# A change to a kernel

A Trainium2 kernel in Tile for eight cores. Each change is traced through the code before it is run; then its result is given, and at the end why.

## The inputs

From the reference program:

~~~python
kernel_name = 'mk_conv_preact_d1_conv_nchw512_d28a3c'
_drawn_inputs = setup_float32
def setup_float32(seed: int = 0):
    np.random.seed(seed)
    _w = jnp.asarray
    def _rec_inputs():
        import jax
        import jax.numpy as jnp
        _gk = jax.random.key(0)
        x = -0.0002928 + 1 * jax.random.normal(jax.random.fold_in(_gk, 1), (4, 512, 64, 32), jnp.float32)
        return x
    x = _rec_inputs()
    def _L0_conv_setup():
        import jax, jax.numpy as jnp
        import numpy as np
        HEADS = 8
        EPS = 1e-05
        def _layernorm(x, gamma, beta):
            mu = jnp.mean(x, axis=-1, keepdims=True)
            var = jnp.var(x, axis=-1, keepdims=True)
            return (x - mu) * jax.lax.rsqrt(var + EPS) * gamma + beta
        key = jax.random.key(0)
        ks = jax.random.split(key, 4)
        dim = 512
        x = jax.random.normal(ks[0], (4, dim, 64, 32), dtype=jnp.float32)
        w_qkv = jax.random.normal(ks[1], (dim, 3 * dim), dtype=jnp.float32) * dim ** (-0.5)
        b_qkv = jnp.zeros((3 * dim,), jnp.float32)
        w_out = jax.random.normal(ks[2], (dim, dim), dtype=jnp.float32) * dim ** (-0.5)
        b_out = jnp.zeros((dim,), jnp.float32)
        gamma1 = jnp.ones((dim,), jnp.float32)
        beta1 = jnp.zeros((dim,), jnp.float32)
        gamma2 = jnp.ones((dim,), jnp.float32)
        beta2 = jnp.zeros((dim,), jnp.float32)
        return {'x': x, 'w_qkv': w_qkv, 'b_qkv': b_qkv, 'w_out': w_out, 'b_out': b_out, 'gamma1': gamma1, 'beta1': beta1, 'gamma2': gamma2, 'beta2': beta2}
    _L0_conv_all = _L0_conv_setup()
    _L0_conv_in = {k: v for k, v in _L0_conv_all.items() if k in ('w_qkv', 'b_qkv', 'w_out', 'b_out', 'gamma1', 'beta1', 'gamma2', 'beta2', )}
    del _L0_conv_all
    return {
        "x": x,
        "L0_conv_w_qkv": _L0_conv_in["w_qkv"],
        "L0_conv_b_qkv": _L0_conv_in["b_qkv"],
        "L0_conv_w_out": _L0_conv_in["w_out"],
        "L0_conv_b_out": _L0_conv_in["b_out"],
        "L0_conv_gamma1": _L0_conv_in["gamma1"],
        "L0_conv_beta1": _L0_conv_in["beta1"],
        "L0_conv_gamma2": _L0_conv_in["gamma2"],
        "L0_conv_beta2": _L0_conv_in["beta2"],
    }
def setup_float32(seed=0):
    import zlib
    import numpy as np
    out = dict(_drawn_inputs(seed))
    spreads = {'L0_conv_b_qkv': (0.0, 0.1),
     'L0_conv_b_out': (0.0, 0.1),
     'L0_conv_gamma1': (1.0, 0.2),
     'L0_conv_beta1': (0.0, 0.1),
     'L0_conv_gamma2': (1.0, 0.2),
     'L0_conv_beta2': (0.0, 0.1)}
    factors = {}
    for name, (base, spread) in spreads.items():
        noise = np.random.default_rng([zlib.crc32(name.encode()), seed]).standard_normal(out[name].shape)
        drawn = base * np.exp(spread * noise) if base else spread * noise
        out[name] = jnp.asarray(drawn.astype(out[name].dtype))
    for name, factor in factors.items():
        out[name] = (out[name] * factor).astype(out[name].dtype)
    return out
def setup_inputs():
    return {k: jnp.asarray(v).astype(jnp.bfloat16) for k, v in setup_float32(0).items()}
~~~

## The kernel

This version passes the check below. Lines that stand in the diff are not repeated here, as marked.

~~~python
from concourse import bass, mybir
from concourse.masks import make_identity
from concourse.replica_groups import get_cc_xor_peer_info
F32 = mybir.dt.float32
BF16 = mybir.dt.bfloat16
ACT = mybir.ActivationFunctionType
OP = mybir.AluOpType
ENG = mybir.EngineType
# ... lines 9 to 20 stand in the diff
    return {"x": (("core_a", "core_b"), None, "hbm", None)}
def kernel(tc, ins, outs):
    nc = tc.nc
    out = outs[0]
    x_d = ins["x"][0].rearrange("c f t -> c (f t)")
    out_d = out.rearrange("b (t p) f w -> b p t (f w)", p=128)
# ... lines 27 to 54 stand in the diff
        stat_r = cp.tile([128, CT, 2], F32, name="stat_r")
# ... lines 56 to 67 stand in the diff
                for arm in tc.SwitchCoreId([ENG.Pool], n=128):
                    peer = get_cc_xor_peer_info(arm.logical, 1)
                    n = peer.peer_dma_mask.bit_count()
# ... lines 71 to 88 stand in the diff
                                    pattern=[[-16, 8], [0, 16]], channel_multiplier=1)
            nc.gpsimd.affine_select(out=gmat[:], in_=gmat[:], compare_op=OP.is_ge, fill=0.0, base=15,
# ... lines 91 to 314 stand in the diff
~~~

## The check

Each version is built for the chip and then run in the instruction-level simulator with its race detector on. The run must end, and the outputs must be finite and agree with the reference within bounds. A version can fail by a data race, a semaphore race, a deadlock, NaN or inf, wrong values, a read of memory that it has not written, or a refusal by the build. The simulator fills memory that was never written with NaN and refuses most reads of bytes that still belong to an earlier tile. Tile gives a tile its slot at its first write; tiles of one tag take their slots in the order in which the code first writes them, while other ready work may be reordered; a deadlock over slots is found when the kernel is built.

## Change 1, to the kernel above

~~~diff
--- before.py
+++ after.py
@@ -9,12 +9,13 @@
 C = 512
 CT = 4
 TOK = 1024
-H = 8
 DH = 64
 NP = 4
 KT = 8
-QC = 256
-NQC = 4
+NL = 4
+LW = TOK // NL
+CHUNKS = [(0, 256), (256, 256), (512, 256), (768, 128), (896, 128)]
+NC_ = len(CHUNKS)
 GROUPS = [list(range(8))]
 SCALE = DH ** -0.5
 def input_shard_spec():
@@ -27,28 +28,29 @@
     with (
         tc.tile_pool(name="const", bufs=1) as cp,
         tc.tile_pool(name="work", bufs=2) as wp,
-        tc.tile_pool(name="pt", bufs=5) as ptp,
+        tc.tile_pool(name="pt", bufs=12) as ptp,
         tc.tile_pool(name="sc", bufs=3, space=bass.MemoryType.PSUM) as scp,
         tc.tile_pool(name="acc", bufs=1, space=bass.MemoryType.PSUM) as accp,
         tc.tile_pool(name="tmp", bufs=1, space=bass.MemoryType.PSUM) as tmpp,
     ):
         x_sb = cp.tile([128, CT, TOK], BF16, name="x_sb")
         xh = cp.tile([128, CT, TOK], BF16, name="xh")
-        res = cp.tile([128, CT, TOK], BF16, name="res")
+        res = x_sb
         wraw = cp.tile([128, CT, 3 * C], BF16, name="wraw")
         wg = cp.tile([128, CT, 3 * C], BF16, name="wg")
         woraw = cp.tile([128, CT, C], BF16, name="woraw")
-        wo = wraw[:, :, 0:C]
+        spare = wraw[:].rearrange("p t f -> p (t f)")
+        wo = spare[:, 0:CT * C].rearrange("p (t f) -> p t f", t=CT)
         vecs = cp.tile([28, 128], BF16, name="vecs")
         vt = cp.tile([128, 28], F32, name="vt")
         vtb = cp.tile([128, 28], BF16, name="vtb")
         bvb = cp.tile([128, C], BF16, name="bvb")
         vbias = cp.tile([128, C], BF16, name="vbias")
-        b1bc = cp.tile([128, CT, 128], BF16, name="b1bc")
         qb = cp.tile([128, NP], F32, name="qb")
         cvec = cp.tile([128, CT], F32, name="cvec")
         ident = cp.tile([128, 128], BF16, name="ident")
-        ones = cp.tile([128, 128], BF16, name="ones")
+        ones = cp.tile([128, 512], BF16, name="ones")
+        onec = cp.tile([128, 128], BF16, name="onec")
         gmat = cp.tile([128, 128], F32, name="gmat")
         eps = cp.tile([128, 1], F32, name="eps")
         stat = cp.tile([128, CT, 2], F32, name="stat")
@@ -56,12 +58,13 @@
         ks = [[cp.tile([128, TOK], BF16, name=f"k{s}_{p}") for p in range(NP)] for s in "or"]
         vs = [[cp.tile([128, KT, 2, DH + 1], BF16, name=f"v{s}_{p}") for p in range(NP)] for s in "or"]
         qs = [cp.tile([128, TOK], BF16, name=f"q_{p}") for p in range(NP)]
-        fin = [cp.tile([128, CT, QC], BF16, name=f"fin{i}") for i in range(NQC)]
-        allf = [cp.tile([128, 8, CT, QC], BF16, name=f"allf{i}") for i in range(NQC)]
+        o_sb = [spare[:, 2048 + 4 * q0:2048 + 4 * (q0 + w)].rearrange("p (i f) -> p i f", f=C) for q0, w in CHUNKS]
+        fin = [cp.tile([128, CT, w], BF16, name=f"fin{i}") for i, (_, w) in enumerate(CHUNKS)]
+        allf = [cp.tile([128, 7, CT, w], BF16, name=f"allf{i}") for i, (_, w) in enumerate(CHUNKS)]
         shared = [stat_r[:]] + [t[:] for t in ks[1]] + [t[:] for t in vs[1]] + [t[:] for t in allf]
         nc.scalar.preload_act_table_set("natural_log_exp_and_others")
-        with tc.collective(replica_groups=GROUPS, sems=1 + 2 * NP + NQC, shared_outs=shared) as cc:
-            s_stat, *rest = cc.sems
+        with tc.collective(replica_groups=GROUPS, sems=2 + 2 * NP + NC_, shared_outs=shared) as cc:
+            s_stat, s_k0b, *rest = cc.sems
             s_k, s_v, s_o = rest[:NP], rest[NP:2 * NP], rest[2 * NP:]
             def to_sibling(dst, src, sem):
                 n = 0
@@ -71,18 +74,37 @@
                     cc.remote_dma(dst, src, remote_sem=sem, pid=peer.peer_pid,
                                   routing_id=peer.peer_routing_id, dma_engine_mask=peer.peer_dma_mask)
                 cc.wait_inc(sem, n, acquire=[dst])
-            for t in range(CT):
-                nc.sync.dma_start(out=x_sb[:, t, :], in_=x_d[128 * t:128 * (t + 1), :])
-            for i, n in enumerate(("gamma1", "beta1", "gamma2", "beta2", "b_out")):
+            def to_rank0(ci):
+                q0, w = CHUNKS[ci]
+                for arm in tc.SwitchCoreId([ENG.Pool, ENG.SP], n=128):
+                    r = arm.logical % 8
+                    base = arm.logical - r
+                    if r:
+                        peer = get_cc_xor_peer_info(arm.logical, r)
+                        cc.remote_dma(allf[ci][:, r - 1], fin[ci][:], remote_sem=s_o[ci], pid=peer.peer_pid,
+                                      routing_id=peer.peer_routing_id, dma_engine_mask=peer.peer_dma_mask)
+                    else:
+                        n = sum(get_cc_xor_peer_info(base + i, i).peer_dma_mask.bit_count() for i in range(1, 8))
+                        nc.sync.dma_start(out=out_d[0, :, :, q0:q0 + w], in_=fin[ci][:])
+                        cc.wait_inc(s_o[ci], n, acquire=[allf[ci][:]])
+                        for i in range(1, 8):
+                            off = TOK * (i % 2) + q0
+                            nc.sync.dma_start(out=out_d[i // 2, :, :, off:off + w], in_=allf[ci][:, i - 1])
+            for eng, t in ((nc.sync, 0), (nc.scalar, 3), (nc.sync, 1), (nc.scalar, 2)):
+                eng.dma_start(out=x_sb[:, t, :], in_=x_d[128 * t:128 * (t + 1), :])
+            wq_d = ins["L0_conv_w_qkv"].rearrange("(t p) f -> p t f", p=128)
+            for i, n in ((0, "gamma1"), (1, "beta1")):
                 nc.scalar.dma_start(out=vecs[4 * i:4 * i + 4, :], in_=ins["L0_conv_" + n].rearrange("(t p) -> t p", p=128))
             nc.scalar.dma_start(out=vecs[20:24, :], in_=ins["L0_conv_b_qkv"][0:C].rearrange("(t p) -> t p", p=128))
-            nc.vector.memset(ones[:], 1.0)
-            nc.vector.memset(eps[:], 1e-5)
-            wq_d = ins["L0_conv_w_qkv"].rearrange("(t p) f -> p t f", p=128)
             for j in (1, 0, 2):
                 nc.sync.dma_start(out=wraw[:, :, C * j:C * (j + 1)], in_=wq_d[:, :, C * j:C * (j + 1)])
+            for i, n in ((2, "gamma2"), (3, "beta2"), (4, "b_out")):
+                nc.sync.dma_start(out=vecs[4 * i:4 * i + 4, :], in_=ins["L0_conv_" + n].rearrange("(t p) -> t p", p=128))
+            nc.sync.dma_start(out=bvb[:], in_=ins["L0_conv_b_qkv"][2 * C:3 * C].unsqueeze(0).partition_broadcast(128))
             nc.sync.dma_start(out=woraw[:], in_=ins["L0_conv_w_out"].rearrange("(t p) f -> p t f", p=128))
-            nc.sync.dma_start(out=bvb[:], in_=ins["L0_conv_b_qkv"][2 * C:3 * C].unsqueeze(0).partition_broadcast(128))
+            nc.vector.memset(ones[:], 1.0)
+            nc.vector.memset(onec[:], 1.0 / C)
+            nc.vector.memset(eps[:], 1e-5)
             make_identity(nc, ident[:])
             nc.gpsimd.memset(gmat[:], 1.0 / 32.0)
             nc.gpsimd.affine_select(out=gmat[:], in_=gmat[:], compare_op=OP.is_ge, fill=0.0, base=0,
@@ -91,224 +113,303 @@
                                     pattern=[[16, 8], [0, 16]], channel_multiplier=-1)
             for p in range(NP):
                 nc.gpsimd.memset(vs[0][p][:, :, :, DH:DH + 1], 1.0)
-            pv = tmpp.tile([128, 28], BF16, name="tmp")
-            nc.tensor.transpose(pv[:, 0:24], vecs[0:24, :], ident[0:24, 0:24])
-            nc.vector.tensor_copy(vtb[:, 0:24], pv[:, 0:24])
-            nc.vector.tensor_copy(vt[:, 0:24], vtb[:, 0:24])
             gam1, bet1, gam2, bet2, bo, bq = (vt[:, 4 * i:4 * i + 4] for i in range(6))
             bet1b, bet2b = vtb[:, 4:8], vtb[:, 12:16]
-            for t in range(CT):
-                bs = wp.tile([128, 2, 6], F32, name="bs", bufs=4)
-                for j in range(2):
-                    nc.vector.bn_stats(bs[:, j, :], x_sb[:, t, 512 * j:512 * (j + 1)])
-                nc.vector.bn_aggr(stat[:, t, :], bs[:])
-            msq = wp.tile([128, CT], F32, name="msq")
-            nc.vector.tensor_tensor(msq[:], stat[:, :, 0], stat[:, :, 0], OP.mult)
-            nc.vector.tensor_tensor(stat[:, :, 1], stat[:, :, 1], msq[:], OP.add)
-            to_sibling(stat_r[:], stat[:], s_stat)
-            ssum = wp.tile([128, CT, 2], F32, name="ssum")
-            nc.vector.tensor_tensor(ssum[:], stat[:], stat_r[:], OP.add)
-            gp = tmpp.tile([128, CT, 2], F32, name="tmp")
-            nc.tensor.matmul(gp[:].rearrange("p a b -> p (a b)"), gmat[:], ssum[:].rearrange("p a b -> p (a b)"), start=True, stop=True)
-            gs = wp.tile([128, CT, 2], F32, name="gs")
-            nc.vector.tensor_copy(gs[:], gp[:])
-            gv = wp.tile([128, CT], F32, name="gv")
-            nc.vector.tensor_tensor(gv[:], gs[:, :, 0], gs[:, :, 0], OP.mult)
-            nc.vector.tensor_tensor(gv[:], gs[:, :, 1], gv[:], OP.subtract)
-            ga = cp.tile([128, CT], F32, name="ga")
-            gd = cp.tile([128, CT], F32, name="gd")
-            nc.scalar.activation(ga[:], gv[:], ACT.Ln, bias=eps[:])
-            nc.scalar.activation(ga[:], ga[:], ACT.Exp, scale=-0.5)
-            nc.vector.scalar_tensor_tensor(gd[:], gs[:, :, 0], -1.0, ga[:], OP.mult, OP.mult)
-            for j in (1, 0):
+            def tmp_ps(shape=(128, 512), dt=F32):
+                return tmpp.tile(list(shape), dt, name="tmp")
+            def scale_w(j, p0, p1, eng):
                 for t in range(CT):
-                    nc.gpsimd.tensor_scalar(wg[:, t, C * j:C * (j + 1)], wraw[:, t, C * j:C * (j + 1)], gam1[:, t:t + 1], None, OP.mult)
-            for t in range(CT):
-                nc.scalar.activation(wg[:, t, 2 * C:3 * C], wraw[:, t, 2 * C:3 * C], ACT.Copy, scale=gam1[:, t:t + 1])
-            for t in range(CT):
-                nc.scalar.activation(b1bc[:, t, :], ones[:], ACT.Copy, scale=bet1[:, t:t + 1])
-            bp = scp.tile([128, 1024], F32, name="sc")
-            for m in range(NP):
-                for t in range(CT):
-                    nc.tensor.matmul(bp[:, m:m + 1], wraw[:, t, 128 * m:128 * (m + 1)], bet1b[:, t:t + 1], start=t == 0, stop=t == CT - 1)
-            for t in range(CT):
-                nc.tensor.matmul(bp[:, 512:1024], b1bc[:, t, :], wraw[:, t, 2 * C:3 * C], start=t == 0, stop=t == CT - 1)
-            nc.vector.tensor_tensor(qb[:], bp[:, 0:NP], bq, OP.add)
-            nc.vector.tensor_tensor(vbias[:], bp[:, 512:1024], bvb[:], OP.add)
-            for j in range(2):
-                cs = slice(512 * j, 512 * (j + 1))
-                gt = wp.tile([128, CT, 512], BF16, name="gt", bufs=1)
-                for t in range(CT):
-                    nc.vector.tensor_scalar(gt[:, t, :], x_sb[:, t, cs], ga[:, t:t + 1], gd[:, t:t + 1], OP.mult, OP.add)
-                st = scp.tile([128, 1024], F32, name="sc")
-                for t in range(CT):
-                    g2 = wp.tile([128, 512], BF16, name="g2", bufs=2)
-                    nc.vector.tensor_tensor(g2[:], gt[:, t, :], gt[:, t, :], OP.mult)
-                    nc.tensor.matmul(st[:, 0:512], ones[:], gt[:, t, :], start=t == 0, stop=t == CT - 1)
-                    nc.tensor.matmul(st[:, 512:1024], ones[:], g2[:], start=t == 0, stop=t == CT - 1)
-                mu = wp.tile([128, 512], BF16, name="mu")
-                m2 = wp.tile([128, 512], F32, name="m2", bufs=1)
-                rr = wp.tile([128, 512], BF16, name="rr")
-                nc.scalar.activation(mu[:], st[:, 0:512], ACT.Copy, scale=1.0 / C)
-                nc.scalar.activation(m2[:], st[:, 0:512], ACT.Square, scale=1.0 / C)
-                nc.vector.scalar_tensor_tensor(m2[:], st[:, 512:1024], 1.0 / C, m2[:], OP.mult, OP.subtract)
-                nc.scalar.activation(m2[:], m2[:], ACT.Ln, bias=eps[:])
-                nc.scalar.activation(rr[:], m2[:], ACT.Exp, scale=-0.5)
-                for t in range(CT):
-                    xc = wp.tile([128, 512], BF16, name="xc", bufs=2)
-                    nc.vector.tensor_tensor(xc[:], gt[:, t, :], mu[:], OP.subtract)
-                    nc.vector.tensor_tensor(xh[:, t, cs], xc[:], rr[:], OP.mult)
-            def k_piece(p, j, ps):
-                for t in range(CT):
-                    nc.tensor.matmul(ps, wg[:, t, C + 128 * p:C + 128 * (p + 1)], xh[:, t, 512 * j:512 * (j + 1)], start=t == 0, stop=t == CT - 1)
-                nc.vector.tensor_copy(ks[0][p][:, 512 * j:512 * (j + 1)], ps)
-                if j == 1:
-                    to_sibling(ks[1][p][:], ks[0][p][:], s_k[p])
-            def q_piece(p, j, ps):
-                for t in range(CT):
-                    nc.tensor.matmul(ps, wg[:, t, 128 * p:128 * (p + 1)], xh[:, t, 512 * j:512 * (j + 1)], start=t == 0, stop=t == CT - 1)
-                nc.vector.tensor_scalar(qs[p][:, 512 * j:512 * (j + 1)], ps, qb[:, p:p + 1], None, OP.add)
-            def v_piece(p, j, ps):
-                for i in range(4):
-                    tt = 4 * j + i
-                    for t in range(CT):
-                        nc.tensor.matmul(ps[:, 128 * i:128 * (i + 1)], xh[:, t, 128 * tt:128 * (tt + 1)],
-                                         wg[:, t, 2 * C + 128 * p:2 * C + 128 * (p + 1)], start=t == 0, stop=t == CT - 1)
-                psv = ps.rearrange("p (i d) -> p i d", i=4)
-                for hh in range(2):
-                    vb = vbias[:, 128 * p + 64 * hh:128 * p + 64 * hh + 64].unsqueeze(1).to_broadcast([128, 4, 64])
-                    nc.vector.tensor_tensor(vs[0][p][:, 4 * j:4 * j + 4, hh, 0:DH], psv[:, :, 64 * hh:64 * hh + 64], vb, OP.add)
-                if j == 1:
-                    to_sibling(vs[1][p][:], vs[0][p][:], s_v[p])
-            def tmp_ps():
-                return tmpp.tile([128, 512], F32, name="tmp")[:]
-            s0 = scp.tile([128, 1024], F32, name="sc")
-            k_piece(0, 0, s0[:, 0:512])
-            q_piece(0, 0, s0[:, 512:1024])
-            s1 = scp.tile([128, 1024], F32, name="sc")
-            k_piece(0, 1, s1[:, 0:512])
-            v_piece(0, 0, s1[:, 512:1024])
-            v_piece(0, 1, tmp_ps())
-            o_sb = {}
-            def finish_chunk(qc):
-                osb = o_sb[qc]
-                on = wp.tile([128, 2, C], BF16, name="on")
-                onT = wp.tile([128, CT, QC], BF16, name="onT")
-                def ln2():
-                    mv = wp.tile([128, 2, 2], F32, name="mv")
+                    cs = slice(C * j + 128 * p0, C * j + 128 * p1)
+                    if eng is nc.scalar:
+                        nc.scalar.activation(wg[:, t, cs], wraw[:, t, cs], ACT.Copy, scale=gam1[:, t:t + 1])
+                    else:
+                        eng.tensor_scalar(wg[:, t, cs], wraw[:, t, cs], gam1[:, t:t + 1], None, OP.mult)
+            def warm(n):
+                ps = tmp_ps()
+                for _ in range(n):
+                    nc.tensor.matmul(ps[:], ones[:, 0:128], ones[:], start=True, stop=True)
+            with tc.manual_schedule(engines={ENG.PE, ENG.Activation}):
+                for t in range(3):
+                    bs = wp.tile([128, 2, 6], F32, name="bs", bufs=3)
+                    for j in range(2):
+                        nc.vector.bn_stats(bs[:, j, :], x_sb[:, t, 512 * j:512 * (j + 1)])
+                    nc.vector.bn_aggr(stat[:, t, :], bs[:])
+                junk = xh[:, 0, :]
+                nc.scalar.activation(junk, x_sb[:, 3, :], ACT.Copy, scale=1.0 / TOK, accum_out=stat[:, 3, 0:1])
+                nc.scalar.activation(junk, x_sb[:, 3, :], ACT.Square, scale=1.0 / 32.0, accum_out=stat[:, 3, 1:2])
+                msq = wp.tile([128, 3], F32, name="msq", bufs=1)
+                nc.vector.tensor_tensor(msq[:], stat[:, 0:3, 0], stat[:, 0:3, 0], OP.mult)
+                nc.vector.tensor_tensor(stat[:, 0:3, 1], stat[:, 0:3, 1], msq[:], OP.add)
+                to_sibling(stat_r[:], stat[:], s_stat)
+                def put_vecs(a, b):
+                    pv = tmp_ps((128, 28), BF16)
+                    nc.tensor.transpose(pv[:, 0:b], vecs[0:b, :], ident[0:b, 0:b])
+                    nc.vector.tensor_copy(vtb[:, a:b], pv[:, a:b])
+                    nc.vector.tensor_copy(vt[:, a:b], vtb[:, a:b])
+                pv8 = tmp_ps((128, 28), BF16)
+                nc.tensor.transpose(pv8[:, 0:8], vecs[0:8, :], ident[0:8, 0:8])
+                nc.vector.tensor_copy(vtb[:, 0:8], pv8[:, 0:8])
+                nc.vector.tensor_copy(vt[:, 0:8], vtb[:, 0:8])
+                warm(8)
+                scale_w(1, 0, 1, nc.scalar)
+                scale_w(0, 0, 1, nc.scalar)
+                warm(8)
+                ssum = wp.tile([128, CT, 2], F32, name="ssum", bufs=1)
+                nc.vector.tensor_tensor(ssum[:], stat[:], stat_r[:], OP.add)
+                gp = tmp_ps((128, CT, 2))
+                nc.tensor.matmul(gp[:].rearrange("p a b -> p (a b)"), gmat[:], ssum[:].rearrange("p a b -> p (a b)"), start=True, stop=True)
+                gs = wp.tile([128, CT, 2], F32, name="gs", bufs=1)
+                nc.vector.tensor_copy(gs[:], gp[:])
+                gv = wp.tile([128, CT], F32, name="gv", bufs=1)
+                nc.vector.tensor_tensor(gv[:], gs[:, :, 0], gs[:, :, 0], OP.mult)
+                nc.vector.tensor_tensor(gv[:], gs[:, :, 1], gv[:], OP.subtract)
+                ga = cp.tile([128, CT], F32, name="ga")
+                gd = cp.tile([128, CT], F32, name="gd")
+                nc.scalar.activation(ga[:], gv[:], ACT.Ln, bias=eps[:])
+                nc.scalar.activation(ga[:], ga[:], ACT.Exp, scale=-0.5)
+                nc.vector.scalar_tensor_tensor(gd[:], gs[:, :, 0], -1.0, ga[:], OP.mult, OP.mult)
+                warm(6)
+                ln = {}
+                def ln_sums(j):
+                    cs = slice(LW * j, LW * (j + 1))
+                    gt = wp.tile([128, CT, LW], BF16, name="gt")
+                    g2 = wp.tile([128, CT, LW], BF16, name="g2")
+                    for t in range(CT):
+                        nc.vector.tensor_scalar(gt[:, t, :], x_sb[:, t, cs], ga[:, t:t + 1], gd[:, t:t + 1], OP.mult, OP.add)
+                        nc.scalar.activation(g2[:, t, :], x_sb[:, t, cs], ACT.Square, scale=ga[:, t:t + 1], bias=gd[:, t:t + 1])
+                    st = tmp_ps((128, 2, LW))
+                    for t in range(CT):
+                        nc.tensor.matmul(st[:, 0, :], onec[:], gt[:, t, :], start=t == 0, stop=t == CT - 1)
+                    for t in range(CT):
+                        nc.tensor.matmul(st[:, 1, :], onec[:], g2[:, t, :], start=t == 0, stop=t == CT - 1)
+                    mu = wp.tile([128, LW], BF16, name="mu")
+                    m2 = wp.tile([128, LW], F32, name="m2")
+                    rr = wp.tile([128, LW], BF16, name="rr")
+                    nc.scalar.activation(m2[:], st[:, 0, :], ACT.Square)
+                    nc.vector.tensor_copy(mu[:], st[:, 0, :])
+                    nc.vector.tensor_tensor(m2[:], st[:, 1, :], m2[:], OP.subtract)
+                    nc.scalar.activation(m2[:], m2[:], ACT.Ln, bias=eps[:])
+                    nc.scalar.activation(rr[:], m2[:], ACT.Exp, scale=-0.5)
+                    xc = wp.tile([128, CT, LW], BF16, name="xc")
+                    for t in range(CT):
+                        nc.vector.tensor_tensor(xc[:, t, :], gt[:, t, :], mu[:], OP.subtract)
+                    ln[j] = (xc, rr)
+                def kq0(j):
+                    xc, rr = ln[j]
+                    cs = slice(LW * j, LW * (j + 1))
+                    ps = scp.tile([128, 1024], F32, name="sc")
+                    for i, off in ((0, C), (1, 0)):
+                        for t in range(CT):
+                            nc.tensor.matmul(ps[:, 512 * i:512 * i + LW], wg[:, t, off:off + 128], xc[:, t, :], start=t == 0, stop=t == CT - 1)
+                    nc.vector.tensor_tensor(ks[0][0][:, cs], ps[:, 0:LW], rr[:], OP.mult)
+                    nc.vector.tensor_tensor(qs[0][:, cs], ps[:, 512:512 + LW], rr[:], OP.mult)
+                    nc.vector.tensor_scalar(qs[0][:, cs], qs[0][:, cs], qb[:, 0:1], None, OP.add)
+                    for t in range(CT):
+                        nc.vector.tensor_tensor(xh[:, t, cs], xc[:, t, :], rr[:], OP.mult)
+                    if j % 2 == 1:
+                        h = slice(512 * (j // 2), 512 * (j // 2) + 512)
+                        to_sibling(ks[1][0][:, h], ks[0][0][:, h], s_k[0] if j == 1 else s_k0b)
+                def k_piece(p, j):
+                    cs = slice(LW * j, LW * (j + 1))
+                    ps = tmp_ps((128, LW))
+                    for t in range(CT):
+                        nc.tensor.matmul(ps[:], wg[:, t, C + 128 * p:C + 128 * (p + 1)], xh[:, t, cs], start=t == 0, stop=t == CT - 1)
+                    nc.vector.tensor_copy(ks[0][p][:, cs], ps[:])
+                    if j == NL - 1:
+                        to_sibling(ks[1][p][:], ks[0][p][:], s_k[p])
+                def q_piece(p, j):
+                    cs = slice(LW * j, LW * (j + 1))
+                    ps = tmp_ps((128, LW))
+                    for t in range(CT):
+                        nc.tensor.matmul(ps[:], wg[:, t, 128 * p:128 * (p + 1)], xh[:, t, cs], start=t == 0, stop=t == CT - 1)
+                    nc.vector.tensor_scalar(qs[p][:, cs], ps[:], qb[:, p:p + 1], None, OP.add)
+                def v_piece(p, j):
+                    ps = tmp_ps((128, 2, 2, DH))
                     for i in range(2):
-                        bs = wp.tile([128, 6], F32, name="bs2", bufs=4)
-                        nc.vector.bn_stats(bs[:], osb[:, i, :])
-                        nc.vector.bn_aggr(mv[:, i, :], bs[:])
-                    rs = wp.tile([128, 2], F32, name="rs")
-                    nc.scalar.activation(rs[:], mv[:, :, 1], ACT.Ln, bias=eps[:])
-                    nc.scalar.activation(rs[:], rs[:], ACT.Exp, scale=-0.5)
+                        tt = 2 * j + i
+                        for t in range(CT):
+                            nc.tensor.matmul(ps[:, i].rearrange("p h d -> p (h d)"), xh[:, t, 128 * tt:128 * (tt + 1)],
+                                             wg[:, t, 2 * C + 128 * p:2 * C + 128 * (p + 1)], start=t == 0, stop=t == CT - 1)
                     for i in range(2):
-                        nc.vector.tensor_scalar(on[:, i, :], osb[:, i, :], mv[:, i, 0:1], rs[:, i:i + 1], OP.subtract, OP.mult)
-                def tr():
-                    tp = tmpp.tile([128, CT, QC], BF16, name="tmp")
-                    for i in range(2):
+                        nc.vector.tensor_tensor(vs[0][p][:, 2 * j + i, :, 0:DH], ps[:, i],
+                                                vbias[:, 128 * p:128 * (p + 1)].rearrange("p (h d) -> p h d", h=2), OP.add)
+                    if j == NL - 1:
+                        to_sibling(vs[1][p][:], vs[0][p][:], s_v[p])
+                def nunits(c):
+                    return 16 * CHUNKS[c][1] // 512
+                accs = {}
+                pts = {}
+                def tiles_of(c, u):
+                    n = 512 // CHUNKS[c][1]
+                    s, k0 = divmod(n * u, KT)
+                    return s, range(k0, k0 + n)
+                def qk(n):
+                    c, p, u = n
+                    q0, w = CHUNKS[c]
+                    s, kts = tiles_of(c, u)
+                    ps = scp.tile([128, 1024], F32, name="sc")
+                    for i, kt in enumerate(kts):
+                        for hh in range(2):
+                            rows = slice(64 * hh, 64 * hh + 64)
+                            nc.tensor.matmul(ps[:, 512 * hh + w * i:512 * hh + w * (i + 1)], ks[s][p][rows, 128 * kt:128 * (kt + 1)],
+                                             qs[p][rows, q0:q0 + w], start=True, stop=True)
+                    pt = ptp.tile([128, 2, 512], BF16, name="pt")
+                    nc.scalar.activation(pt[:].rearrange("p h k -> p (h k)"), ps[:], ACT.Exp, scale=SCALE)
+                    pts[n] = pt
+                def pv_(n):
+                    c, p, u = n
+                    q0, w = CHUNKS[c]
+                    nq = w // 128
+                    s, kts = tiles_of(c, u)
+                    last = nunits(c) - 1
+                    if u == 0:
+                        accs[c, p] = accp.tile([128, nq, 2, DH + 1], F32, name="acc")
+                    acc, pt = accs[c, p], pts.pop(n)
+                    for i, kt in enumerate(kts):
+                        for hh in range(2):
+                            for qt in range(nq):
+                                nc.tensor.matmul(acc[:, qt, hh, :], pt[:, hh, w * i + 128 * qt:w * i + 128 * (qt + 1)],
+                                                 vs[s][p][:, kt, hh, :], start=u == 0 and i == 0 and hh == 0 and qt == 0,
+                                                 stop=u == last and i == len(kts) - 1, skip_group_check=True)
+                    if u == last:
+                        rz = wp.tile([128, nq, 2, 1], F32, name="rz")
+                        nc.vector.reciprocal(rz[:], acc[:, :, :, DH:DH + 1])
+                        nc.vector.tensor_tensor(
+                            o_sb[c][:, :, 128 * p:128 * (p + 1)].rearrange("p q (h d) -> p q h d", h=2),
+                            acc[:, :, :, 0:DH], rz[:].to_broadcast([128, nq, 2, DH]), OP.mult)
+                def finish_chunk(c):
+                    q0, w = CHUNKS[c]
+                    nq = w // 128
+                    osb = o_sb[c]
+                    on = wp.tile([128, nq, C], BF16, name="on")
+                    onT = wp.tile([128, CT, w], BF16, name="onT")
+                    mv = wp.tile([128, nq, 2], F32, name="mv")
+                    rs = wp.tile([128, nq], F32, name="rs")
+                    def stats():
+                        for i in range(nq):
+                            bs = wp.tile([128, 6], F32, name="bs2", bufs=4)
+                            nc.vector.bn_stats(bs[:], osb[:, i, :])
+                            nc.vector.bn_aggr(mv[:, i, :], bs[:])
+                    def norm():
+                        nc.scalar.activation(rs[:], mv[:, :, 1], ACT.Ln, bias=eps[:])
+                        nc.scalar.activation(rs[:], rs[:], ACT.Exp, scale=-0.5)
+                        for i in range(nq):
+                            nc.vector.tensor_scalar(on[:, i, :], osb[:, i, :], mv[:, i, 0:1], rs[:, i:i + 1], OP.subtract, OP.mult)
+                    def tr():
+                        tp = tmp_ps((128, CT, w), BF16)
+                        for i in range(nq):
+                            for t in range(CT):
+                                nc.tensor.transpose(tp[:, t, 128 * i:128 * (i + 1)], on[:, i, 128 * t:128 * (t + 1)], ident[:])
+                        nc.vector.tensor_copy(onT[:], tp[:])
+                    def proj(ct0, n):
+                        ps = tmp_ps((128, n, w))
+                        for i in range(n):
+                            for t in range(CT):
+                                nc.tensor.matmul(ps[:, i, :], wo[:, t, 128 * (ct0 + i):128 * (ct0 + i + 1)], onT[:, t, :], start=t == 0, stop=t == CT - 1)
+                        nc.vector.tensor_tensor(fin[c][:, ct0:ct0 + n, :], ps[:], res[:, ct0:ct0 + n, q0:q0 + w], OP.add)
+                        if ct0 + n == CT:
+                            to_rank0(c)
+                    n = 1 if w == 256 else 2
+                    return [stats, norm, tr] + [lambda ct=ct: proj(ct, n) for ct in range(0, CT, n)]
+                def prep_wo():
+                    for t in range(CT):
+                        nc.vector.tensor_scalar(wo[:, t, :], woraw[:, t, :], gam2[:, t:t + 1], None, OP.mult)
+                    ps = tmp_ps((128, CT))
+                    for m in range(CT):
                         for t in range(CT):
-                            nc.tensor.transpose(tp[:, t, 128 * i:128 * (i + 1)], on[:, i, 128 * t:128 * (t + 1)], ident[:])
-                    nc.vector.tensor_copy(onT[:], tp[:])
-                def proj(half):
-                    ps = tmpp.tile([128, 2, QC], F32, name="tmp")
-                    for i in range(2):
-                        ct = 2 * half + i
+                            nc.tensor.matmul(ps[:, m:m + 1], woraw[:, t, 128 * m:128 * (m + 1)], bet2b[:, t:t + 1], start=t == 0, stop=t == CT - 1)
+                    nc.vector.tensor_tensor(cvec[:], ps[:], bo, OP.add)
+                    nc.vector.tensor_tensor(cvec[:], cvec[:], bet1, OP.add)
+                def prep_res(t):
+                    xg = wp.tile([128, TOK], BF16, name="xg")
+                    nc.vector.tensor_scalar(xg[:], xh[:, t, :], gam1[:, t:t + 1], cvec[:, t:t + 1], OP.mult, OP.add)
+                    nc.vector.tensor_tensor(res[:, t, :], xg[:], x_sb[:, t, :], OP.add)
+                def prep_vecs():
+                    put_vecs(8, 24)
+                def prep_bias():
+                    ps = tmp_ps((128, NP))
+                    for m in range(NP):
                         for t in range(CT):
-                            nc.tensor.matmul(ps[:, i, :], wo[:, t, 128 * ct:128 * (ct + 1)], onT[:, t, :], start=t == 0, stop=t == CT - 1)
-                    nc.vector.tensor_tensor(fin[qc][:, 2 * half:2 * half + 2, :], ps[:], res[:, 2 * half:2 * half + 2, QC * qc:QC * (qc + 1)], OP.add)
-                    if half == 1:
-                        inc = cc.remote_dma_broadcast_einops(
-                            allf[qc][:].rearrange("p r t q -> p r (t q)"), fin[qc][:].rearrange("p t q -> p (t q)"), remote_sem=s_o[qc], repeat="R p f -> S p R f")
-                        cc.wait_inc(s_o[qc], inc, acquire=[allf[qc][:]])
-                        for r in range(8):
-                            off = TOK * (r % 2) + QC * qc
-                            nc.sync.dma_start(out=out_d[r // 2, :, :, off:off + QC], in_=allf[qc][:, r])
-                return [ln2, tr, lambda: proj(0), lambda: proj(1)]
-            def prep_out():
-                for t in range(CT):
-                    nc.gpsimd.tensor_scalar(wo[:, t, :], woraw[:, t, :], gam2[:, t:t + 1], None, OP.mult)
-                ps = tmpp.tile([128, CT], F32, name="tmp")
-                for m in range(CT):
-                    for t in range(CT):
-                        nc.tensor.matmul(ps[:, m:m + 1], woraw[:, t, 128 * m:128 * (m + 1)], bet2b[:, t:t + 1], start=t == 0, stop=t == CT - 1)
-                nc.vector.tensor_tensor(cvec[:], ps[:], bo, OP.add)
-                nc.vector.tensor_tensor(cvec[:], cvec[:], bet1, OP.add)
-                for t in range(CT):
-                    nc.gpsimd.tensor_scalar(res[:, t, :], xh[:, t, :], gam1[:, t:t + 1], cvec[:, t:t + 1], OP.mult, OP.add)
-                for t in range(CT):
-                    nc.gpsimd.tensor_tensor(res[:, t, :], res[:, t, :], x_sb[:, t, :], OP.add)
-            blocks = [(qc, p) for p in range(NP) for qc in (0, 1)] + [(2, p) for p in range(NP)] + [(3, p) for p in range(NP)]
-            units = [(b, u) for b in range(len(blocks)) for u in range(KT)]
-            fill = {}
-            for p in range(1, NP):
-                b = 8 * (p - 1)
-                for i, f in enumerate((lambda p=p: k_piece(p, 0, tmp_ps()), lambda p=p: k_piece(p, 1, tmp_ps()),
-                                       lambda p=p: v_piece(p, 0, tmp_ps()), lambda p=p: v_piece(p, 1, tmp_ps()),
-                                       lambda p=p: q_piece(p, 0, tmp_ps()))):
-                    fill.setdefault(b + 1 + i, []).append(f)
-            fill.setdefault(23, []).append(prep_out)
-            for p in range(NP):
-                fill.setdefault(25 + p, []).append(lambda p=p: q_piece(p, 1, tmp_ps()))
-            def schedule_finish(qc, j):
-                for i, f in enumerate(finish_chunk(qc)):
-                    fill.setdefault(j + i, []).append(f)
-            accs = {}
-            pts = {}
-            def qk(n):
-                b, u = units[n]
-                qc, p = blocks[b]
-                s = 0 if u < 4 else 1
-                kt0 = 2 * (u % 4)
-                ps = scp.tile([128, 1024], F32, name="sc")
-                for i in range(2):
-                    for hh in range(2):
-                        rows = slice(64 * hh, 64 * hh + 64)
-                        nc.tensor.matmul(ps[:, 512 * hh + 256 * i:512 * hh + 256 * i + 256],
-                                         ks[s][p][rows, 128 * (kt0 + i):128 * (kt0 + i + 1)],
-                                         qs[p][rows, QC * qc:QC * (qc + 1)], start=True, stop=True)
-                pt = ptp.tile([128, 2, 2, QC], BF16, name="pt")
-                nc.scalar.activation(pt[:].rearrange("p h k q -> p (h k q)"), ps[:], ACT.Exp, scale=SCALE)
-                pts[n] = pt
-            def pv_(n):
-                b, u = units[n]
-                qc, p = blocks[b]
-                s = 0 if u < 4 else 1
-                kt0 = 2 * (u % 4)
-                if u == 0:
-                    accs[b] = accp.tile([128, 2, 2, DH + 1], F32, name="acc")
-                acc, pt = accs[b], pts.pop(n)
-                for i in range(2):
-                    for hh in range(2):
-                        for qt in range(2):
-                            nc.tensor.matmul(acc[:, qt, hh, :], pt[:, hh, i, 128 * qt:128 * (qt + 1)],
-                                             vs[s][p][:, kt0 + i, hh, :],
-                                             start=u == 0 and i == 0 and hh == 0 and qt == 0,
-                                             stop=u == KT - 1 and i == 1, skip_group_check=True)
-                if u == KT - 1:
-                    if p == 0:
-                        o_sb[qc] = wp.tile([128, 2, C], BF16, name="osb", bufs=3)
-                    rz = wp.tile([128, 2, 2, 1], F32, name="rz")
-                    nc.vector.reciprocal(rz[:], acc[:, :, :, DH:DH + 1])
-                    nc.vector.tensor_tensor(
-                        o_sb[qc][:, :, 128 * p:128 * (p + 1)].rearrange("p q (h d) -> p q h d", h=2),
-                        acc[:, :, :, 0:DH], rz[:].to_broadcast([128, 2, 2, DH]), OP.mult)
-            nb = len(units) // 2
-            with tc.manual_schedule(engines={ENG.PE}):
-                for j in range(nb + 1):
-                    if j < nb:
-                        qk(2 * j)
-                        qk(2 * j + 1)
-                    for f in fill.pop(j, []):
+                            nc.tensor.matmul(ps[:, m:m + 1], wraw[:, t, 128 * m:128 * (m + 1)], bet1b[:, t:t + 1], start=t == 0, stop=t == CT - 1)
+                    nc.vector.tensor_tensor(qb[:], ps[:], bq, OP.add)
+                def prep_vbias():
+                    ps = tmp_ps()
+                    for t in range(CT):
+                        nc.tensor.matmul(ps[:], bet1b[:, t:t + 1].to_broadcast([128, 128]), wraw[:, t, 2 * C:3 * C], start=t == 0, stop=t == CT - 1)
+                    nc.vector.tensor_tensor(vbias[:], ps[:], bvb[:], OP.add)
+                prep_vecs()
+                prep_bias()
+                ln_sums(0)
+                kq0(0)
+                ln_sums(1)
+                qk((0, 0, 0))
+                scale_w(2, 0, 1, nc.scalar)
+                kq0(1)
+                prep_vbias()
+                qk((0, 0, 1))
+                ln_sums(2)
+                qk((1, 0, 0))
+                qk((1, 0, 1))
+                kq0(2)
+                v_piece(0, 0)
+                v_piece(0, 1)
+                qk((0, 0, 2))
+                ln_sums(3)
+                qk((1, 0, 2))
+                qk((2, 0, 0))
+                kq0(3)
+                v_piece(0, 2)
+                v_piece(0, 3)
+                qk((2, 0, 1))
+                qk((2, 0, 2))
+                head = [(0, 0, 0), (0, 0, 1), (1, 0, 0), (1, 0, 1), (0, 0, 2), (1, 0, 2), (2, 0, 0), (2, 0, 1), (2, 0, 2)]
+                order = [(0, 0, 3), (1, 0, 3), (2, 0, 3)] + [(c, 0, u) for c in range(NC_) for u in range(nunits(c))
+                                                            if not (c < 3 and u < 4)]
+                order += [(c, p, u) for p in range(1, NP) for c in range(NC_) for u in range(nunits(c))]
+                pv_order = [(c, p, u) for p in range(NP) for c in range(NC_) for u in range(nunits(c))]
+                nb = (len(order) + 1) // 2
+                done = set(head)
+                fill = {}
+                def put(j, f):
+                    while j in fill:
+                        j += 1
+                    fill[j] = f
+                    return j
+                for j in (2, 1, 0):
+                    pass
+                pos = 0
+                put(1, lambda: [scale_w(j, 1, NP, nc.vector) for j in (1, 2, 0)])
+                for p in range(1, NP):
+                    b = (p - 1) * 16
+                    start = 2 if p == 1 else b - 2
+                    step = (14.0 if p == 1 else 16.0) / 12
+                    seq = [lambda i=i, p=p: k_piece(p, i) for i in range(NL)]
+                    seq += [lambda i=i, p=p: v_piece(p, i) for i in range(NL)]
+                    seq += [lambda i=i, p=p: q_piece(p, i) for i in range(NL)]
+                    for i, f in enumerate(seq):
+                        put(int(start + step * i), f)
+                extra = [prep_wo] + [lambda t=t: prep_res(t) for t in range(CT)]
+                for i, f in enumerate(extra):
+                    put(28 + i, f)
+                k = 0
+                for j in range(nb + 40):
+                    if k == len(pv_order) and j >= nb and not fill:
+                        break
+                    avail = set(done)
+                    for n in order[2 * j:2 * j + 2]:
+                        qk(n)
+                        done.add(n)
+                    f = fill.pop(j, None)
+                    if f:
                         f()
-                    if j > 0:
-                        for n in (2 * j - 2, 2 * j - 1):
-                            pv_(n)
-                            b, u = units[n]
-                            qc, p = blocks[b]
-                            if u == KT - 1 and p == NP - 1:
-                                schedule_finish(qc, j + 1)
-                for j in sorted(fill):
-                    for f in fill[j]:
-                        f()
+                    lag = len(done) - k
+                    m = 3 if (lag > 5 and not f) else 2
+                    for _ in range(m):
+                        if k < len(pv_order) and pv_order[k] in (avail if j < nb else done):
+                            c, p, u = pv_order[k]
+                            pv_(pv_order[k])
+                            k += 1
+                            if p == NP - 1 and u == nunits(c) - 1:
+                                jj = j
+                                for g in finish_chunk(c):
+                                    jj = put(jj + 1, g)
~~~

### Trace

1. Inventory in diff order.
 - Constants: `NL = 4`, `LW = 256`, five `CHUNKS` (three of 256 columns, two of 128).
 - Pools: tag `pt` goes from 5 to 12 slots; `sc`, `acc`, `tmp` keep 3, 1, 1 in PSUM.
 - Aliases: `res = x_sb`; `wo` and `o_sb` are slices of `wraw`. `b1bc` goes, `onec` arrives, `ones` widens, `allf` holds 7 slots.
 - Semaphores: `s_k0b` is added, and one `s_o` per chunk (5).
 - `to_rank0` replaces the broadcast; DMA loads are reordered.
 - Vector loading splits into 0:8 and 8:24; statistics of t=3 move to ScalarE `accum_out`.
 - LayerNorm, k, q, v pieces work in 256 columns; `kq0` handles p=0.
 - `qk` and `pv_` take (c, p, u), `finish_chunk` takes c; a head of 9 units, then `order`, `pv_order` and the `fill` dictionary.

2. SBUF space, bytes per partition.
 - Constants: x_sb 8192, xh 8192, wraw 12288, wg 12288, woraw 4096, bvb and vbias 2048, ks 16384, vs 8 × 2080 = 16640, qs 8192, fin 8192, allf 7 × 8192 = 57344. The small ones (vecs, vt, vtb, ident, ones, onec, gmat, eps, statistics, qb, cvec, ga, gd) come to 2604. Total 156460.
 - pt: 12 × 2048 = 24576.
 - Work, two each of gt, g2, xc, on, onT, xg (2048), m2 (1024), mu and rr (512): 28672. Small work tiles are about 420.
 - Sum about 210128. The Trainium skill's SBUF page gives about 208 KiB usable, which is 212992. Small padding of a few hundred bytes still leaves room.

3. PSUM banks. An `sc` tile is 4096 bytes, two banks, so 6. `acc` at nq=2 is 2·2·65·4 = 1040 bytes, one bank. `tmp` at most 2048 bytes, one bank. Eight in all, the full count.

4. Does aliasing into `wraw` destroy raw weights early? `spare` has 6144 elements: wo takes 0:2048, and the last chunk ends at 2048 + 4·1024 = 6144. Readers are `scale_w`, `prep_bias`, `prep_vbias`. The last are `put(1, lambda: [scale_w(j, 1, NP, nc.vector) ...])`, traced at j=1. The first `o_sb` write needs `u == last` of (0,0), u=7. Trip j=0 does u=0,1,2; j=1 runs the fill before its pv; u=7 comes at j=4. The write follows the reads in the code, so the tile dependency orders it.

5. `res = x_sb`: `prep_res` reads `x_sb[:, t, :]` and writes it in place at the same elements. Its other readers, statistics and `ln_sums`, are traced before the loop. Closed by position.

6. Vectors: `put_vecs(8, 24)` transposes `vecs[0:24, :]`, rows 0:24 all loaded, and fills `vt[:, 8:24]`. `pv8` fills 0:8. `prep_bias` needs `bq` = vt[:, 20:24], and `prep_vecs()` stands just before it.

7. Slots of `pt`. Head gives 9 outstanding.
 - j=0: 11, lag 11, no fill, three pv, 8 left.
 - j=1: 10; (0,0,3) is available, (0,0,4) is not, 9 left.
 - j=2: 11; one pv, 10.
 - j=3: 12; two pv, 10.
 - j=4: 12, then 10.

 The peak equals 12, so every exponential has a slot without waiting on a later pv.

8. p=0 operands. `kq0(0)` writes q columns 0:256 and k columns 0:256 before `qk((0, 0, 0))`, which reads keys 0,1. `qk((0,0,1))` reads keys 2,3 after `kq0(1)`. `qk((1,0,0))` reads q 256:512, also from `kq0(1)`. `qk((2,0,0))` reads q 512:768, written by `kq0(2)`. (0,0,2) reads keys 4,5 after `kq0(2)`. (0,0,3) reads keys 6,7, after `kq0(3)`. Sound.

9. Does each p ≥ 1 have its q before its first qk? `order` begins with 3 units; then p=0 contributes 4 + 4 + 4 for c=0..2 (u=4..7) and 4 + 4 for c=3,4. That is 23 entries, indices 0 to 22. Index 23 is (0,1,0). `for n in order[2 * j:2 * j + 2]` therefore traces it at j=11, with indices 22 and 23.

10. Placement of the p=1 pieces: `start = 2`, `step = 14.0 / 12`, slot `int(start + step * i)`. For i=0..7 the values are 2, 3, 4, 5, 6, 7, 9, 10: four k pieces and four v pieces. i=8 is `q_piece(1, 0)`: 2 + 9.33 = 11.33, slot 11, free because only slot 1 was taken before. `put` can only move later, never earlier.

11. Order inside trip j=11: the `qk(n)` loop comes first, then `f = fill.pop(j, None)` and `f()`. So qk((0,1,0)) issues matmuls reading `qs[p][rows, q0:q0 + w]` = qs[1][:, 0:256] before `q_piece(1, 0)` writes `qs[p][:, cs]` for the same columns. Could another line write qs[1]? `kq0` writes only `qs[0]`; the only other writer is `q_piece`. At that point no element of `qs[1]` has been written, since i=8 is the earliest q piece of p=1.

12. Could scheduling repair this? The matmul precedes the write in the code, so the tracked relation is write-after-read: the write must come after. PE is also inside `tc.manual_schedule(engines={ENG.PE, ENG.Activation})`. Every schedule reads qs[1] first.

13. Other pieces. p=2: start 14, taken, so the first goes to 15; `q_piece(2, 0)` lands at 24, while (0,2,0) is index 55, j=27. p=3: `q_piece(3, 0)` at 40, while (0,3,0) is index 87, j=43. The other p=1 pieces: `q_piece(1, 1)` at 12 for (1,1,0), index 31, j=15. Only the first p=1 unit is early. Its k, keys 0,1, was written at slot 2.

14. `to_rank0`: rank r sends into slot r−1, and rank 0 sums the counts over i=1..7 before `wait_inc`. `s_k[0]` and `s_k0b` each get one half, so no shared count. The lines that fix which core's output is compared are left out.

15. Weighing. The space and slots hold narrowly, and the aliases are ordered. The read of `qs[1]` columns 0:256 at j=11 ahead of their only writer is certain on every schedule. The tile has had no first write, so the read meets never-written memory; the symptom, if it ran on, would be NaN through the exponential. The expectation is a failure by unwritten read, with NaN as the second possibility.

Verdict before the run: it reads memory that it has not written, or goes out of bounds (chance of passing: 4 in 100).

### Result

The version read memory that it had not written, or went out of bounds.

~~~text
concourse.bass_interp.WorkerFailure: Worker process crashed during simulation: 1 (exit code 1), 2 (exit code 1), 3 (exit code 1), 5 (exit code 1), 6 (exit code 1), 7 (exit code 1), 8 (exit code 1)
Worker 1 raised RuntimeError: Attempt to read data for sbuf tensor q_1_148 (id: 42) accessed memory that's uninitialized
(The other workers' errors are in this exception's `raised`, and on stderr.)
~~~

## Trying a fix

Steps 9 to 11 found this fault: `q_1` in the message is `qs[1]`, which `qk((0,1,0))` reads before `q_piece(1, 0)` in trip 11. Putting each pair's q pieces ahead of its v pieces supplies the earlier write, since v is needed only by `pv_`.

~~~diff
--- before.py
+++ after.py
@@ -385,6 +385,6 @@
                     step = (14.0 if p == 1 else 16.0) / 12
                     seq = [lambda i=i, p=p: k_piece(p, i) for i in range(NL)]
+                    seq += [lambda i=i, p=p: q_piece(p, i) for i in range(NL)]
                     seq += [lambda i=i, p=p: v_piece(p, i) for i in range(NL)]
-                    seq += [lambda i=i, p=p: q_piece(p, i) for i in range(NL)]
                     for i, f in enumerate(seq):
                         put(int(start + step * i), f)
~~~

For p=1 the q pieces take trips 6, 7, 9, 10, before trip 11; the v pieces take 11 to 14, before the first p=1 `pv_` at trip 16. For p=2 and p=3 v ends at trips 28 and 44, where the fill precedes any `pv_`. Occupied trips are unchanged, so the peak of 12 `pt` tiles stays. The remaining risk is a hidden fault in `to_rank0` or its output on rank 0 alone. Chance of passing: 77 in 100.

The patched version passed the check.

The pass confirms that every pair's q columns are now written before they are read, and that no second fault hid behind the first in the check. The patched version was not run on a chip. The patch cures the fault and swaps no more than two kinds of pieces. It gives up the early send of v: for p=1, `v_piece(1, 3)` moves from trip 10 to trip 14. Another place to mend would be the trip itself: with its fill ahead of its `qk` calls, `q_piece(1, 0)` in slot 11 would stand before `qk((0,1,0))`. That was not run.

## Why change 1 failed

The rule comes from the checker's statement: a version can fail by a read of memory that it has not written. A dependency follows the order of the code, so a read that stands ahead of every write of its tile cannot be made to wait for one.

The passing kernel also ran its `qk` calls ahead of the fill. There `q_piece(p, 0, tmp_ps())` for p=1 stood in slot 5, and block 2, the first of p=1, began at j=8.

The fault is not one of the simulator alone: a chip (not run) would make those scores from whatever bytes `qs[1]` held, so they would be wrong.

The trace in hindsight. The forecast before the first run was right, and steps 9 to 11 decided it. Recounted and found to hold: the space total near 210128 against 212992, eight banks, the `pt` peak of 12, index 55 at j=27 against slot 24, index 87 at j=43 against slot 40. The failing run reached the simulator, so the build accepted the narrow counts of steps 2, 3 and 7. It stopped too early to settle steps 4, 5 and 14; the patched version leaves those lines alone and passed, so the check found no fault in them. Step 14 said openly that the lines fixing which core's output is compared are left out; the finding does not rest on them.

To carry over. When producers are spread over numbered fill slots of a hand-ordered loop, compute each first consumer's trip and require the producer's slot to be strictly smaller wherever the trip issues consumers before its fill.
